# A change to a kernel

A Trainium2 kernel in raw Bass. Each change is traced through the code before it is run; then its result is given, and at the end why.

## The inputs

From the reference program:

~~~python
kernel_name = 'mk_adj_preln_d1_adj_r2_a1c786'
_drawn_inputs = setup_inputs
def setup_inputs(seed: int=0):
    np.random.seed(seed)
    _w = jnp.asarray
    def _rec_inputs():
        import jax
        import jax.numpy as jnp
        _gk = jax.random.key(seed)
        x = -0.0005207 + 1.001 * jax.random.normal(jax.random.fold_in(_gk, 1), (8, 1024, 64), jnp.float32)
        _a = jax.random.bernoulli(jax.random.fold_in(_gk, 2), 0.0078125, (8, 1024, 1024))
        adj = _a.astype(jnp.int32)
        return (x, adj)
    x, adj = _rec_inputs()
    def _L0_gnn_setup():
        import jax, jax.numpy as jnp
        import numpy as np
        B, M, D, H, NBT = (128, 128, 64, 8, 5)
        NEG_SLOPE = 0.2
        key = jax.random.key(seed)
        ks = jax.random.split(key, 10)
        s = 1.0 / np.sqrt(D)
        sp = 1.0 / np.sqrt(D * H)
        return {'atom_embeddings': jax.random.normal(ks[0], (B, M, D), dtype=jnp.float32), 'edges': jax.random.randint(ks[1], (B, M, M), 0, NBT, dtype=jnp.int32), 'Wq': jax.random.normal(ks[2], (D, D * H), dtype=jnp.float32) * s, 'bq': jnp.zeros((D * H,), dtype=jnp.float32), 'Wk': jax.random.normal(ks[3], (D, D * H), dtype=jnp.float32) * s, 'bk': jnp.zeros((D * H,), dtype=jnp.float32), 'Wv': jax.random.normal(ks[4], (D, D * H), dtype=jnp.float32) * s, 'bv': jnp.zeros((D * H,), dtype=jnp.float32), 'edge_bias': jax.random.normal(ks[5], (NBT, H), dtype=jnp.float32) * 0.1, 'Wp': jax.random.normal(ks[6], (D * H, D), dtype=jnp.float32) * sp, 'bp': jnp.zeros((D,), dtype=jnp.float32)}
    _L0_gnn_all = _L0_gnn_setup()
    _L0_gnn_in = {k: v for k, v in _L0_gnn_all.items() if k in ('Wq', 'bq', 'Wk', 'bk', 'Wv', 'bv', 'edge_bias', 'Wp', 'bp')}
    del _L0_gnn_all
    return {'x': x, 'adj': adj, 'L0_gnn_Wq': _L0_gnn_in['Wq'], 'L0_gnn_bq': _L0_gnn_in['bq'], 'L0_gnn_Wk': _L0_gnn_in['Wk'], 'L0_gnn_bk': _L0_gnn_in['bk'], 'L0_gnn_Wv': _L0_gnn_in['Wv'], 'L0_gnn_bv': _L0_gnn_in['bv'], 'L0_gnn_edge_bias': _L0_gnn_in['edge_bias'], 'L0_gnn_Wp': _L0_gnn_in['Wp'], 'L0_gnn_bp': _L0_gnn_in['bp']}
def setup_inputs(seed=0):
    import zlib
    import numpy as np
    out = dict(_drawn_inputs(seed))
    spreads = {'L0_gnn_bq': (0.0, 0.8),
     'L0_gnn_bk': (0.0, 0.8),
     'L0_gnn_bv': (0.0, 0.1),
     'L0_gnn_bp': (0.0, 0.1)}
    factors = {'L0_gnn_edge_bias': 6.929}
    for name, (base, spread) in spreads.items():
        noise = np.random.default_rng([zlib.crc32(name.encode()), seed]).standard_normal(out[name].shape)
        drawn = base * np.exp(spread * noise) if base else spread * noise
        out[name] = jnp.asarray(drawn.astype(out[name].dtype))
    for name, factor in factors.items():
        out[name] = (out[name] * factor).astype(out[name].dtype)
    return out
~~~

## The kernel

This version passes the check below. Parts that the changes do not touch are left out, as marked.

~~~python
from contextlib import ExitStack
import concourse.bass as bass
from concourse import mybir
ALU = mybir.AluOpType
ACT = mybir.ActivationFunctionType
AX_X = mybir.AxisListType.X
F32 = mybir.dt.float32
F32R = mybir.dt.float32r
BF16 = mybir.dt.bfloat16
I32 = mybir.dt.int32
P = 128
NEG = -(2.0 ** 100)
LEAST = -3.0e38
EPS = 1e-5
def preln_graph_attention(nc, x, adj, Wq, bq, Wk, bk, Wv, bv, edge_bias, Wp, bp, out):
    B, M, D = x.shape
    H = edge_bias.shape[1]
    assert (D, H, M % (8 * P)) == (64, 8, 0) and M == 1024
    TILES = B * M // P
    TPG = M // P
# ... lines 21 to 29 stand in the diff
    adj_tiles = adj.rearrange("b (t p) n -> (b t) p n", p=P)
    with ExitStack() as ctx:
        def sb(name, shape, dt=F32):
# ... lines 33 to 44 stand in the diff
        out_const = sb("out_const", [P, D])
# ... lines 46 to 68 stand in the diff
                         for i in range(3))
        bq_col, bk_col, bv_col, bqk = (temp[:, 2816 + 4 * i:2820 + 4 * i] for i in range(4))
        bp_row = temp[0:1, 2832:2896]
        eb_row = temp[0:1, 2896:2904].rearrange("p (c a) -> p a c", a=2)
        ones = temp[:, 2944:3072]
        wp_bv = temp[:, 3072:3328].rearrange("p (c d) -> p c d", c=PAIRS)
        head_const = temp[:, 3328:3336]
        h_doubled = temp[:, 4096:6144].rearrange("p (s t a d) -> p s t a d", s=4, t=MT, a=2)
        row_sum = temp[:, 3392:3456]
        row_var = temp[:, 3456:3520]
        row_std = temp[:, 3520:3584]
        row_rstd = temp[:, 3584:3648]
        u_parts = sb("u_parts", [P, H], F32R)
        bank = [ctx.enter_context(nc.psum_tensor(f"bank{i}", [P, 1024 if i < 2 else 512], F32)) for i in range(6)]
        score_banks = bank[0:2]
        turn_banks = bank[2:4]
        o_bank = bank[4]
        misc = bank[5]
# ... lines 87 to 90 left out
        ones_ready = sem("ones_ready")
# ... lines 92 to 94 left out
        h_ready = sem("h_ready")
# ... lines 96 to 100 left out
        folded = sem("folded")
        h_doubled_ready = sem("h_doubled_ready")
        h_turned = sem("h_turned")
        h_hi = sem("h_hi")
# ... lines 105 to 110 stand in the diff
        v_copied = sem("v_copied")
        q_products = sem("q_products")
        q_hi = sem("q_hi")
# ... lines 114 to 130 stand in the diff
        out_products = sem("out_products")
        res_ready = sem("res_ready")
# ... lines 133 to 140 stand in the diff
            for i in range(2):
                sp.dma_start(x_all[:, 32 * i:32 * i + 32, :], x_tiles[:, 32 * i:32 * i + 32, :]).then_inc(x_in[i], 16)
            for dst, src in ((wq_in, Wq), (wk_in, Wk), (wv_in, Wv),
                             (wp_in, Wp.rearrange("(c p) d -> p c d", p=P))):
                sp.dma_start(dst, src).then_inc(weights_in, 16)
            for dst, src in ((bq_col, bq), (bk_col, bk), (bv_col, bv)):
                with nc.allow_non_contiguous_dma(reason="three vectors of 512"):
                    sp.dma_start(dst, src.rearrange("(c p) -> p c", p=P)).then_inc(weights_in, 16)
            sp.dma_start(bp_row, bp.rearrange("(a d) -> a d", a=1)).then_inc(weights_in, 16)
            sp.dma_start(temp[0:1, 2896:2904], edge_bias[1:2, :]).then_inc(weights_in, 16)
# ... lines 151 to 174 stand in the diff
        def _(pool):
            nc.gpsimd.memset(ident[:, :], 0.0).then_inc(ident_zero, 1)
            pool.wait_ge(ident_zero, 1)
# ... lines 178 to 184 stand in the diff
                pool.nop(nofuse=True)
                nc.gpsimd.tensor_scalar(masks[:, t, :], adj_in[:, t % 2, :], 1.0, 0.0, ALU.min, ALU.max)\
                    .then_inc(clamped, 1)
                pool.wait_ge(clamped, k + 1)
# ... lines 189 to 198 stand in the diff
                    pool.wait_ge(h_turned, k - 3)
# ... lines 200 to 215 stand in the diff
            pe.wait_ge(ident_ready, 1)
            for src, dst, c0 in ((wq_in, turn_banks[0], 0), (wk_in, turn_banks[0], 256), (wv_in, turn_banks[1], 0)):
                for c in range(PAIRS):
                    last = pe.transpose(dst[:, c0 + D * c:c0 + D * c + D], src[:, P * c:P * c + P], ident[0:D, 0:D])
            last.then_inc(w_turned, 1)
            pe.wait_ge(wT_ready, 3)
            pe.wait_ge(ones_ready, 1)
            pe.wait_ge(bias_products, PAIRS + 1)
            for a in range(2):
                rows = slice(D * a, D * a + D)
                first, second = score_banks[a][:, 0:512], score_banks[a][:, 512:1024]
# ... lines 227 to 234 left out
                last = pe.matmul(sums, ones[0:1, :], eb_row[:, a, :], start=False, stop=True)
            last.then_inc(fold_ready, 1)
# ... lines 237 to 239 left out
            pe.matmul(turn_banks[0][:, 0:D], ones[0:1, :], bp_row, start=False, stop=True).then_inc(fold_ready, 1)
            pe.wait_ge(h_ready, 2)
            pe.wait_ge(folded, 6)
            def turn_h(k):
                if k >= 4:
                    pe.wait_ge(h_lo, k - 3)
                pe.wait_ge(h_doubled_ready, 2 * k + 2)
                dst = score_banks[k % 4 // 2][:, 512 * (k % 2):512 * (k % 2) + 512]
                for t in range(MT):
                    last = pe.transpose(dst[:, P * t:P * t + P],
                                        h_doubled[:, k % 4, t].rearrange("p a d -> p (a d)"), ident[:, :])
                last.then_inc(h_turned, 1)
            def beta_block(k):
# ... lines 253 to 345 stand in the diff
                t = slice(32 * i, 32 * i + 32)
                act.wait_ge(ln_step, 2 * i + 2)
                nc.scalar.activation(x_sq[:, t, :], x_all[:, t, :], ACT.Square).then_inc(squares_ready, 1)
# ... lines 349 to 352 left out
            u_hi = u_parts[0:D, :].rearrange("p (c a) -> p a c", a=2)
            for a in range(2):
                nc.scalar.activation(g_hi[:, a], score_banks[a][0:D, 0:256].rearrange("p (c d) -> p c d", d=D),
                                     ACT.Copy, scale=QSCALE).then_inc(hi_weights, 1)
                nc.scalar.activation(u_hi[:, a], score_banks[a][0:D, 256:260], ACT.Copy, scale=QSCALE)\
# ... lines 358 to 420 stand in the diff
                t = slice(32 * i, 32 * i + 32)
                dve.wait_ge(x_in[i], 16)
                nc.vector.tensor_reduce(row_sum[:, t], x_all[:, t, :], AX_X, ALU.add).then_inc(ln_step, 1)
                dve.wait_ge(ln_step, 2 * i + 1)
                nc.vector.scalar_tensor_tensor(x_all[:, t, :], row_sum[:, t].unsqueeze(2).to_broadcast([P, 32, D]),
                                               -1.0 / D, x_all[:, t, :], ALU.mult, ALU.add).then_inc(ln_step, 1)
            dve.wait_ge(squares_ready, 2)
            nc.vector.tensor_reduce(row_sum, x_sq, AX_X, ALU.add).then_inc(bias_products, 1)
            dve.wait_ge(weights_in, 16 * 9)
            dve.wait_ge(bias_products, 1)
            nc.vector.tensor_scalar(row_var, row_sum, 1.0 / D, EPS, ALU.mult, ALU.add).then_inc(ln_step, 1)
# ... lines 432 to 436 left out
            for dst, src in ((wqT, turn_banks[0][:, 0:256]), (wkT, turn_banks[0][:, 256:512]),
                             (wvT, turn_banks[1][:, 0:256])):
                nc.vector.tensor_copy(dst, src.rearrange("p (c d) -> p c d", d=D)).then_inc(wT_ready, 1)
            dve.wait_ge(std_ready, 1)
            nc.vector.reciprocal(row_rstd, row_std).then_inc(ln_step, 1)
            dve.wait_ge(ln_step, 6)
            for i in range(2):
                t = slice(32 * i, 32 * i + 32)
                nc.vector.scalar_tensor_tensor(h_rows[:, t, :], x_all[:, t, :], 0.0,
                                               row_rstd[:, t].unsqueeze(2).to_broadcast([P, 32, D]),
                                               ALU.max, ALU.mult).then_inc(h_ready, 1)
# ... lines 448 to 452 left out
            for a in range(2):
                rows = slice(D * a, D * a + D)
                first, second = score_banks[a][:, 0:512], score_banks[a][:, 512:1024]
                nc.vector.scalar_tensor_tensor(g_lo[:, a], first[0:D, 0:256].rearrange("p (c d) -> p c d", d=D),
                                               QSCALE, g_hi[:, a].bitcast(F32), ALU.mult, ALU.subtract)
                nc.vector.scalar_tensor_tensor(u_lo[:, a], first[0:D, 256:260], QSCALE, u_hi[:, a].bitcast(F32),
                                               ALU.mult, ALU.subtract).then_inc(folded, 1)
                nc.vector.tensor_copy(vp[rows, :, :], second[rows, 0:256].rearrange("p (c d) -> p c d", d=D))
                nc.vector.tensor_scalar(q_bias[rows, :], second[rows, 256:260], QSCALE, None, ALU.mult)\
                    .then_inc(folded, 1)
                nc.vector.tensor_copy(head_const.rearrange("p (c a) -> p a c", a=2)[:, a],
                                      (o_bank, misc)[a][:, 0:PAIRS])
# ... lines 465 to 471 stand in the diff
            for k in range(2 * B):
                last = nc.vector.tensor_tensor(beta[:, 32 * k:32 * k + 32].rearrange("p (h t) -> p h t", h=H),
# ... lines 474 to 551 stand in the diff
    import numpy as _np
    import concourse.bacc as _bacc
    from concourse import mybir as _mybir
# ... lines 555 to 557 left out
    for name in _INS:
        a = _np.ascontiguousarray(inputs[name])
        arrays[f"in_{name}_dram"] = a
        args.append(nc.dram_tensor(f"in_{name}_dram", a.shape, _mybir.dt.from_np(a.dtype), kind="ExternalInput").ap())
# ... lines 562 to 566 left out
~~~

## The check

Each version is built for the chip and then run in the instruction-level simulator with its race detector on. The run must end, and the outputs must be finite and agree with the reference within bounds. A version can fail by a data race, a semaphore race, a deadlock, NaN or inf, wrong values, a read of memory that it has not written, or a refusal by the build. The simulator fills memory that was never written with NaN and refuses most reads of bytes that still belong to an earlier tile.

## Change 1, to the kernel above

~~~diff
--- before.py
+++ after.py
@@ -21,9 +21,12 @@
     MT = TPG // 2
     BLK = MT * P
     PAIRS = H // 2
-    GPB = 2 * H
-    LAG = 3
+    UNITS = 2 * H * MT
     QSCALE = 1.0 / 8.0
+    RELU, Y, TURN, EXP = 3, 4, 5, 6
+    PV, O_COPY, DEN, DEN_INV, ROWS, NORM, PAIR, PROJECT, FINAL = 15, 22, 21, 22, 23, 24, 25, 26, 27
+    QT = 5
+    K0 = 20
     x_tiles = x.rearrange("b (t p) d -> p (b t) d", p=P)
     x_blocks = x.rearrange("b (k t p) d -> (b k) p t d", p=P, t=MT)
     out_blocks = out.rearrange("b (k t p) d -> (b k) p t d", p=P, t=MT)
@@ -33,12 +36,12 @@
             return ctx.enter_context(nc.sbuf_tensor(name, shape, dt))
         def sem(name):
             return ctx.enter_context(nc.semaphore(name))
-        h_twice_hi = sb("h_twice_hi", [P, B * M], F32R)
-        h_twice_lo = sb("h_twice_lo", [P, B * M], F32R)
-        h_rows = sb("h_rows", [P, TILES, D])
-        v_ones = sb("v_ones", [P, TPG, D + 1])
-        beta = sb("beta", [P, 4 * TILES * 2])
-        beta_quarter = sb("beta_quarter", [P, 4 * TILES * 2])
+        h_twice_hi = sb("h_twice_hi", [P, 2 * M], F32R)
+        h_twice_lo = sb("h_twice_lo", [P, 2 * M], F32R)
+        v_next = sb("v_next", [P, TPG, D])
+        v_now = sb("v_now", [P, TPG, D])
+        ones_col = sb("ones_col", [P, 1])
+        beta = sb("beta", [P, B * UNITS])
         g_parts = sb("g_parts", [P, H * D], F32R)
         q_bias = sb("q_bias", [P, PAIRS])
         vp = sb("vp", [P, PAIRS, D])
@@ -46,23 +49,29 @@
         ident = sb("ident", [P, P])
         w = sb("w", [P, 8, M])
         r = sb("r", [P, 2, M])
-        pt = sb("pt", [P, 2, TPG, BLK])
+        pt = sb("pt", [P, 2, 2, TPG, BLK])
+        sum4 = sb("sum4", [P, TPG // 2, BLK])
+        sum2 = sb("sum2", [P, TPG // 4, BLK])
+        sum1 = sb("sum1", [P, 2, BLK])
         masks = sb("masks", [P, TPG, M], BF16)
         adj_in = sb("adj_in", [P, 2, M], I32)
-        qt = sb("qt", [P, 2, BLK], F32R)
-        o_copy = sb("o_copy", [D + 1, BLK])
-        o_norm = sb("o_norm", [P, MT, 2, D])
+        qt = sb("qt", [P, 2, 2, BLK], F32R)
+        o_copy = sb("o_copy", [P, BLK])
+        o_norm = sb("o_norm", [P, MT, 2 * D])
         o_turned = sb("o_turned", [P, PAIRS, BLK])
         x_res = sb("x_res", [P, 2, MT, D])
         out_rows = sb("out_rows", [P, 2, MT, D])
         wmax = sb("wmax", [P, 2, MT])
-        vmax = sb("vmax", [P, MT])
-        vmax_leaky = sb("vmax_leaky", [P, MT])
-        shift = sb("shift", [P, MT])
-        den_inv = sb("den_inv", [P, MT])
+        shift_neg = sb("shift_neg", [P, MT])
+        shift = sb("shift", [P, 2, MT])
+        den_inv = sb("den_inv", [P, MT * 2])
+        h_store = nc.dram_tensor("h_store", (P, TILES, D), F32, kind="Internal").ap()
+        hi_store = nc.dram_tensor("hi_store", (P, B * M), F32, kind="Internal").ap()
+        lo_store = nc.dram_tensor("lo_store", (P, B * M), F32, kind="Internal").ap()
         x_all = w[:, 0:4, :].rearrange("p s (t d) -> p (s t) d", d=D)
         x_sq = w[:, 4:8, :].rearrange("p s (t d) -> p (s t) d", d=D)
-        temp = pt[:, :, :, :].rearrange("p s t m -> p (s t m)")
+        temp = pt[:, :, :, :, :].rearrange("p s a t m -> p (s a t m)")
+        h_rows = temp[:, 8192:12288].rearrange("p (t d) -> p t d", d=D)
         wq_in, wk_in, wv_in = (temp[0:D, 512 * i:512 * i + 512] for i in range(3))
         wp_in = temp[:, 1536:1792].rearrange("p (c d) -> p c d", c=PAIRS)
         wqT, wkT, wvT = (temp[:, 2048 + 256 * i:2304 + 256 * i].rearrange("p (c d) -> p c d", c=PAIRS)
@@ -105,6 +114,10 @@
         h_lo = sem("h_lo")
         beta_products = sem("beta_products")
         beta_ready = sem("beta_ready")
+        h_stored = sem("h_stored")
+        parts_stored = [sem(f"parts_stored{i}") for i in range(4)]
+        parts_in = sem("parts_in")
+        v_in = sem("v_in")
         adj_landed = [sem(f"adj_landed{i}") for i in range(2)]
         clamped = sem("clamped")
         masks_ready = sem("masks_ready")
@@ -114,17 +127,19 @@
         q_lo = sem("q_lo")
         scores_ready = sem("scores_ready")
         scores_taken = sem("scores_taken")
-        vmax_ready = sem("vmax_ready")
-        leaky_ready = sem("leaky_ready")
+        neg_ready = sem("neg_ready")
         shift_ready = sem("shift_ready")
         relu_ready = sem("relu_ready")
         y_ready = sem("y_ready")
         y_turned = sem("y_turned")
         probs_ready = sem("probs_ready")
+        pair_sums = sem("pair_sums")
+        key_sums = sem("key_sums")
         pv_done = sem("pv_done")
         o_copied = sem("o_copied")
+        den_products = sem("den_products")
+        den_ready = sem("den_ready")
         o_rows = sem("o_rows")
-        den_ready = sem("den_ready")
         o_normed = sem("o_normed")
         pair_turned = sem("pair_turned")
         pair_copied = sem("pair_copied")
@@ -133,8 +148,10 @@
         out_ready = sem("out_ready")
         x_res_in = [sem(f"x_res_in{i}") for i in range(2)]
         out_done = [sem(f"out_done{i}") for i in range(2)]
-        def graph_of(b, g):
-            return (b, g) if g < GPB else ((b + 1) % B, g - GPB)
+        def graph_of(b, k):
+            return (b, k) if k < UNITS else ((b + 1) % B, k - UNITS)
+        def later(count, least=1):
+            return not isinstance(count, int) or count >= least
         block = ctx.enter_context(nc.Block())
         @block.sync
         def _(sp):
@@ -151,24 +168,56 @@
             for half in range(2):
                 sp.dma_start(x_res[:, half], x_blocks[half]).then_inc(x_res_in[half], 16)
             def load_adj(b, src_b, t):
-                k = TPG * b + t
-                if not isinstance(k, int) or k >= 2:
-                    sp.wait_ge(masks_ready, k - 1)
+                i = TPG * b + t
+                if later(i, 2):
+                    sp.wait_ge(masks_ready, i - 1)
                 sp.dma_start(adj_in[:, t % 2, :], adj_tiles[bass.ds(TPG * src_b + t, 1)].rearrange("a p n -> (a p) n"))\
                     .then_inc(adj_landed[t % 2], 16)
-            for t in range(TPG):
+            def load_parts(slot, src_b):
+                for dst, src in ((h_twice_hi, hi_store), (h_twice_lo, lo_store)):
+                    sp.dma_start(dst[:, bass.ds(M * slot, M)].bitcast(F32), src[:, bass.ds(M * src_b, M)]).then_inc(parts_in, 16)
+            def load_v(src_b):
+                sp.dma_start(v_next[:, :, :], h_store[:, bass.ds(TPG * src_b, TPG), :]).then_inc(v_in, 16)
+            for t in range(2):
+                load_adj(0, 0, t)
+            sp.wait_ge(h_ready, 2)
+            sp.dma_start(h_store, h_rows).then_inc(h_stored, 16)
+            for k in range(2 * B):
+                sp.wait_ge(h_lo, k + 1)
+                sp.dma_start(hi_store[:, BLK * k:BLK * k + BLK], h_twice_hi[:, BLK * (k % 4):BLK * (k % 4) + BLK].bitcast(F32))\
+                    .then_inc(parts_stored[k % 4], 16)
+                sp.dma_start(lo_store[:, BLK * k:BLK * k + BLK], h_twice_lo[:, BLK * (k % 4):BLK * (k % 4) + BLK].bitcast(F32))\
+                    .then_inc(parts_stored[k % 4], 16)
+            sp.wait_ge(h_stored, 16)
+            load_v(0)
+            for i in range(4):
+                sp.wait_ge(parts_stored[i], 32 * 2 * B // 4)
+            sp.wait_ge(beta_products, 2 * B)
+            load_parts(0, 0)
+            for t in range(2, TPG):
                 load_adj(0, 0, t)
             with sp.Fori(0, B) as b:
                 nxt = (b + 1) % B
                 for half in range(2):
-                    for t in range(MT * half, MT * half + MT):
-                        load_adj(b + 1, nxt, t)
+                    load_adj(b + 1, nxt, MT * half)
+                    load_adj(b + 1, nxt, MT * half + 1)
+                    if half == 0:
+                        sp.wait_ge(scores_ready, UNITS * b + 1)
+                        load_parts(nxt % 2, nxt)
+                        sp.wait_ge(v_copied, b + 1)
+                        load_v(nxt)
+                        load_adj(b + 1, nxt, 2)
+                        load_adj(b + 1, nxt, 3)
                     sp.wait_ge(out_ready, 2 * b + half + 1)
                     sp.dma_start(out_blocks[bass.ds(2 * b + half, 1)].rearrange("a p t d -> p (a t) d"),
                                  out_rows[:, half]).then_inc(out_done[half], 16)
                     sp.wait_ge(out_done[half], 16 * b + 16)
                     sp.dma_start(x_res[:, half], x_blocks[bass.ds(2 * nxt + half, 1)]
                                  .rearrange("a p t d -> p (a t) d")).then_inc(x_res_in[half], 16)
+                    if half == 0:
+                        continue
+                    load_adj(b + 1, nxt, 6)
+                    load_adj(b + 1, nxt, 7)
             for half in range(2):
                 sp.wait_ge(x_res_in[half], 16 * (B + 1))
         @block.gpsimd
@@ -178,7 +227,7 @@
             nc.gpsimd.affine_select(out=ident[:, :], in_=ident[:, :], compare_op=ALU.not_equal, fill=1.0, base=0,
                                     pattern=[[-1, P]], channel_multiplier=1).then_inc(ident_ready, 1)
             nc.gpsimd.memset(ones, 1.0).then_inc(ones_ready, 1)
-            nc.gpsimd.memset(v_ones[:, :, D:D + 1], 1.0).then_inc(ones_ready, 1)
+            nc.gpsimd.memset(ones_col[:, :], 1.0).then_inc(ones_ready, 1)
             def make_mask(b, t):
                 k = TPG * b + t
                 pool.wait_ge(adj_landed[t % 2], 16 * (MT * b + t // 2 + 1))
@@ -189,10 +238,21 @@
                 pool.nop(nofuse=True)
                 nc.gpsimd.tensor_scalar(masks[:, t, :], masks[:, t, :], -1.0, -NEG, ALU.add, ALU.mult)\
                     .then_inc(masks_ready, 1)
-            def copy_v(src_b):
-                nc.gpsimd.tensor_copy(v_ones[:, :, 0:D], h_rows[:, bass.ds(TPG * src_b, TPG), :]).then_inc(v_copied, 1)
-            for t in range(TPG):
-                make_mask(0, t)
+            def copy_v(b):
+                pool.wait_ge(v_in, 16 * b + 16)
+                pool.nop(nofuse=True)
+                nc.gpsimd.tensor_copy(v_now[:, :, :], v_next[:, :, :]).then_inc(v_copied, 1)
+            def sum_keys(b, p, a):
+                i = 2 * (PAIRS * 2 * b + p) + a
+                probs = pt[:, p % 2, a, :, :]
+                pool.wait_ge(probs_ready, 2 * MT * i + 2 * MT)
+                nc.gpsimd.tensor_tensor(sum4[:, :, :], probs[:, 0:4, :], probs[:, 4:8, :], ALU.add).then_inc(pair_sums, 1)
+                pool.wait_ge(pair_sums, 2 * i + 1)
+                nc.gpsimd.tensor_tensor(sum2[:, :, :], sum4[:, 0:2, :], sum4[:, 2:4, :], ALU.add).then_inc(pair_sums, 1)
+                if later(i, 2):
+                    pool.wait_ge(den_products, i // 2 if isinstance(i, int) else PAIRS * 2 * b + p)
+                pool.wait_ge(pair_sums, 2 * i + 2)
+                nc.gpsimd.tensor_tensor(sum1[:, a, :], sum2[:, 0, :], sum2[:, 1, :], ALU.add).then_inc(key_sums, 1)
             for k in range(2 * B):
                 pool.wait_ge(h_ready, k // B + 1)
                 if k >= 4:
@@ -200,16 +260,22 @@
                 for a in range(2):
                     nc.gpsimd.tensor_copy(h_doubled[:, k % 4, :, a, :], h_rows[:, MT * k:MT * k + MT, :])\
                         .then_inc(h_doubled_ready, 1)
+            for t in range(TPG):
+                make_mask(0, t)
             copy_v(0)
             with pool.Fori(0, B) as b:
-                pool.wait_ge(scores_taken, 64 * b + 32)
-                for t in range(MT):
-                    make_mask(b + 1, t)
-                pool.wait_ge(scores_taken, 64 * b + 64)
+                for p in range(2 * PAIRS):
+                    sum_keys(b, p, 0)
+                    if p in (4, 5):
+                        pool.wait_ge(scores_taken, UNITS * b + UNITS // 2)
+                        make_mask(b + 1, 2 * (p - 4))
+                        make_mask(b + 1, 2 * (p - 4) + 1)
+                    sum_keys(b, p, 1)
+                pool.wait_ge(scores_taken, UNITS * b + UNITS)
                 for t in range(MT, TPG):
                     make_mask(b + 1, t)
-                pool.wait_ge(pv_done, GPB * b + GPB)
-                copy_v((b + 1) % B)
+                pool.wait_ge(pv_done, 2 * PAIRS * (b + 1))
+                copy_v(b + 1)
         @block.tensor
         def _(pe):
             pe.wait_ge(weights_in, 16 * 9)
@@ -253,93 +319,115 @@
                 pe.wait_ge(h_lo, k + 1)
                 for t in range(MT * k, MT * k + MT):
                     dst = turn_banks[1][:, H * t:H * t + H]
-                    pe.matmul(dst, h_twice_hi[:, P * t:P * t + P], u_parts[:, :], start=True, stop=False)
-                    last = pe.matmul(dst, h_twice_lo[:, P * t:P * t + P], u_parts[:, :], start=False, stop=True)
+                    rows = slice(P * (t % 16), P * (t % 16) + P)
+                    pe.matmul(dst, h_twice_hi[:, rows], u_parts[:, :], start=True, stop=False)
+                    last = pe.matmul(dst, h_twice_lo[:, rows], u_parts[:, :], start=False, stop=True)
                 last.then_inc(beta_products, 1)
             for k in range(2 * B + 2):
                 if k < 2 * B:
                     turn_h(k)
                 if k >= 2:
                     beta_block(k - 2)
-            pe.wait_ge(beta_ready, 2 * B + 1)
-            def scores(b, g, mt):
-                u = 4 * (GPB * b + g) + mt
-                gb, gg = graph_of(b, g)
-                pe.wait_ge(q_lo, GPB * b + g + 1)
-                if not isinstance(u, int) or u >= 2:
+            pe.wait_ge(beta_ready, 2 * B)
+            def scores(b, k):
+                u = UNITS * b + k
+                gb, kk = graph_of(b, k)
+                p, a, mt = kk // 8, kk // MT % 2, kk % MT
+                if kk == 0:
+                    pe.wait_ge(parts_in, 32 * (b + k // UNITS) + 32)
+                if kk % MT == 0:
+                    pe.wait_ge(q_lo, 4 * PAIRS * b + k // MT + 1)
+                if later(u, 2):
                     pe.wait_ge(scores_taken, u - 1)
                 for j in range(2):
-                    dst = score_banks[mt % 2][:, 512 * j:512 * j + 512]
-                    stat = qt[:, g % 2, P * mt:P * mt + P]
-                    pe.matmul(dst, stat, h_twice_hi[:, bass.ds(M * gb + 512 * j, 512)], start=True, stop=False)
-                    last = pe.matmul(dst, stat, h_twice_lo[:, bass.ds(M * gb + 512 * j, 512)], start=False, stop=True)
+                    dst = score_banks[k % 2][:, 512 * j:512 * j + 512]
+                    stat = qt[:, p % 2, a, P * mt:P * mt + P]
+                    keys = bass.ds(M * (gb % 2) + 512 * j, 512)
+                    pe.matmul(dst, stat, h_twice_hi[:, keys], start=True, stop=False)
+                    last = pe.matmul(dst, stat, h_twice_lo[:, keys], start=False, stop=True)
                 last.then_inc(scores_ready, 1)
-            def project_q(b, g):
-                gb, gg = graph_of(b, g)
-                half, c = gg // H, gg % H // 2
-                for n, part in enumerate((h_twice_hi, h_twice_lo)):
+            def project_q(b, k):
+                gb, kk = graph_of(b, k)
+                half, c = kk // (UNITS // 2), kk // 8 % PAIRS
+                if kk == 0:
+                    pe.wait_ge(parts_in, 32 * (b + k // UNITS) + 32)
+                for i, part in enumerate((h_twice_hi, h_twice_lo)):
                     last = pe.matmul(misc[:, :], g_parts[:, P * c:P * c + P],
-                                     part[:, bass.ds(M * gb + BLK * half, BLK)], start=(n == 0), stop=(n == 1))
+                                     part[:, bass.ds(M * (gb % 2) + BLK * half, BLK)], start=(i == 0), stop=(i == 1))
                 last.then_inc(q_products, 1)
-            def step(b, g, mt):
-                n = GPB * b + g
-                scores(b, g + (mt == MT - 1), (mt + 1) % MT)
-                if g >= 1:
-                    u = 4 * (n - 1) + mt
-                    pe.wait_ge(y_ready, u + 1)
-                    for j in range(2):
-                        if not isinstance(u, int) or u >= 1:
-                            pe.wait_ge(probs_ready, 2 * (u - 1) + j + 1)
-                        for t in range(MT):
-                            last = pe.transpose(turn_banks[j][:, P * t:P * t + P],
-                                                w[:, 4 * ((g - 1) % 2) + mt, P * (MT * j + t):P * (MT * j + t) + P],
-                                                ident[:, :])
-                        last.then_inc(y_turned, 1)
-                if g >= 2 and mt >= 1:
-                    if mt == 1:
-                        pe.wait_ge(probs_ready, 8 * (n - 2) + 8)
-                        if not isinstance(n, int) or n >= 3:
-                            pe.wait_ge(o_copied, n - 2)
-                        if g % GPB == 2:
-                            pe.wait_ge(v_copied, b + (g == GPB + 2) + 1)
-                    for t in ((0, 1), (2, 3, 4), (5, 6, 7))[mt - 1]:
-                        last = pe.matmul(o_bank[0:D + 1, :], v_ones[:, t, :], pt[:, g % 2, t, :],
-                                         start=(t == 0), stop=(t == TPG - 1))
-                    if mt == MT - 1:
+            def turn_y(b, k):
+                u = UNITS * b + k
+                pe.wait_ge(y_ready, u + 1)
+                for j in range(2):
+                    if later(u, 1):
+                        pe.wait_ge(probs_ready, 2 * (u - 1) + j + 1)
+                    for t in range(MT):
+                        last = pe.transpose(turn_banks[j][:, P * t:P * t + P],
+                                            w[:, k % 8, P * (MT * j + t):P * (MT * j + t) + P], ident[:, :])
+                    last.then_inc(y_turned, 1)
+            def step(b, k):
+                pairs = 2 * PAIRS * b
+                scores(b, k + 1)
+                if k >= TURN:
+                    turn_y(b, k - TURN)
+                since = k - PV
+                if since >= 0 and since % 8 < 7:
+                    p, s = since // 8, since % 8
+                    if s == 0:
+                        pe.wait_ge(probs_ready, 16 * (pairs + p) + 16)
+                        if later(pairs + p, 1):
+                            pe.wait_ge(o_copied, pairs + p)
+                        if p % (2 * PAIRS) == 0:
+                            pe.wait_ge(v_copied, b + p // (2 * PAIRS) + 1)
+                    for t in ((0, 1) if s == 0 else (s + 1,)):
+                        for a in range(2):
+                            last = pe.matmul(o_bank[D * a:D * a + D, :], v_now[:, t, :], pt[:, p % 2, a, t, :],
+                                             start=(t == 0), stop=(t == TPG - 1))
+                    if s == 6:
                         last.then_inc(pv_done, 1)
-                if g >= LAG and mt == 0:
-                    pe.wait_ge(o_copied, n - 2)
-                    pe.wait_ge(q_lo, n + 1 if g % 2 else n + 2)
+                if k >= PAIR and (k - PAIR) % 8 == 0:
+                    pe.wait_ge(o_normed, pairs + (k - PAIR) // 8 + 1)
                     for t in range(MT):
-                        last = pe.transpose(misc[:, (D + 1) * t:(D + 1) * t + D + 1], o_copy[:, P * t:P * t + P],
-                                            ident[0:D + 1, 0:D + 1])
-                    last.then_inc(o_rows, 1)
-                if g % 2 == 1 and mt == 1:
-                    if g >= LAG:
-                        pe.wait_ge(o_normed, n - 2)
-                    project_q(b, g + 1)
-                if g % 2 == 0 and g >= LAG and mt == 1:
-                    pe.wait_ge(o_normed, n - 2)
-                    for t in range(MT):
-                        last = pe.transpose(misc[:, P * t:P * t + P], o_norm[:, t, :, :].rearrange("p a d -> p (a d)"),
-                                            ident[:, :])
+                        last = pe.transpose(misc[:, P * t:P * t + P], o_norm[:, t, :], ident[:, :])
                     last.then_inc(pair_turned, 1)
-                if g in (GPB // 2 + 2, GPB + 2) and mt == 2:
-                    pe.wait_ge(pair_copied, H * b + (g - 2) // 2)
+                if k >= PROJECT and (k - PROJECT) % 32 == 24:
+                    pe.wait_ge(pair_copied, pairs + (k - PROJECT) // 8 + 1)
                     for t in range(MT):
                         for c in range(PAIRS):
                             last = pe.matmul(misc[:, D * t:D * t + D], o_turned[:, c, P * t:P * t + P], vp[:, c, :],
                                              start=(c == 0), stop=(c == PAIRS - 1))
                     last.then_inc(out_products, 1)
+                if (k + QT) % 8 == 0:
+                    done = (k + QT) // 8 - 4
+                    if k - PAIR >= 0:
+                        pe.wait_ge(pair_copied, pairs + done + 1)
+                    if k - PROJECT >= 24:
+                        pe.wait_ge(out_ready, 2 * b + (k - PROJECT + 8) // 32)
+                    project_q(b, k + QT)
+                if k >= DEN and (k - DEN) % 8 == 0:
+                    p = (k - DEN) // 8
+                    pe.wait_ge(key_sums, 2 * (pairs + p) + 2)
+                    pe.wait_ge(q_lo, 2 * (pairs + (k + QT) // 8) + 2)
+                    for t in range(MT):
+                        for a in range(2):
+                            last = pe.matmul(misc[:, 2 * t + a:2 * t + a + 1], sum1[:, a, P * t:P * t + P], ones_col[:, :],
+                                             start=True, stop=True)
+                    last.then_inc(den_products, 1)
+                if k >= ROWS and (k - ROWS) % 8 == 0:
+                    p = (k - ROWS) // 8
+                    pe.wait_ge(o_copied, pairs + p + 1)
+                    pe.wait_ge(den_ready, pairs + p + 1)
+                    for t in range(MT):
+                        last = pe.transpose(misc[:, P * t:P * t + P], o_copy[:, P * t:P * t + P], ident[:, :])
+                    last.then_inc(o_rows, 1)
+            pe.wait_ge(parts_in, 32)
             project_q(0, 0)
-            scores(0, 0, 0)
-            for g in range(LAG):
-                for mt in range(MT):
-                    step(0, g, mt)
+            scores(0, 0)
+            for k in range(K0):
+                step(0, k)
             with pe.Fori(0, B) as b:
-                for g in range(LAG, LAG + GPB):
-                    for mt in range(MT):
-                        step(b, g, mt)
+                for k in range(K0, K0 + UNITS):
+                    step(b, k)
         @block.scalar
         def _(act):
             for i in range(2):
@@ -358,63 +446,66 @@
                     .then_inc(hi_weights, 1)
             for k in range(2 * B):
                 act.wait_ge(h_turned, k + 1)
-                nc.scalar.activation(h_twice_hi[:, BLK * k:BLK * k + BLK],
+                if k >= 4:
+                    act.wait_ge(parts_stored[k % 4], 32 * (k // 4))
+                    act.wait_ge(beta_products, k - 3)
+                nc.scalar.activation(h_twice_hi[:, BLK * (k % 4):BLK * (k % 4) + BLK],
                                      score_banks[k % 4 // 2][:, 512 * (k % 2):512 * (k % 2) + 512], ACT.Copy)\
                     .then_inc(h_hi, 1)
-            def q_hi_part(b, g, a):
-                n = GPB * b + g
-                gb, gg = graph_of(b, g)
-                c = gg % H // 2
-                act.wait_ge(q_products, (GPB // 2) * b + g // 2 + 1)
-                if not isinstance(n, int) or n >= 2:
-                    act.wait_ge(scores_ready, 4 * (n - 2 + a) + 4)
-                rows = slice(D * a, D * a + D)
-                nc.scalar.activation(qt[0:D, a, :], misc[rows, :], ACT.Identity, bias=q_bias[rows, c:c + 1])\
-                    .then_inc(q_hi, 1)
-            def step(b, g, mt):
-                n = GPB * b + g
-                if g >= 1:
-                    u = 4 * (n - 1) + mt
-                    gb, gg = graph_of(b, g - 1)
-                    if not isinstance(u, int) or u >= 2:
-                        act.wait_ge(y_ready, u - 1)
-                    act.wait_ge(scores_taken, u + 1)
-                    nc.scalar.activation(r[:, mt % 2, :], w[:, 4 * ((g - 1) % 2) + mt, :], ACT.Relu,
-                                         bias=beta[:, bass.ds(4 * (GPB * gb + gg) + mt, 1)], scale=4.0)\
-                        .then_inc(relu_ready, 1)
-                ge, me = (g - 1, mt - 1) if mt else (g - 2, MT - 1)
-                if ge >= 0:
-                    ne = GPB * b + ge
-                    u = 4 * ne + me
-                    if me == 0 and (not isinstance(ne, int) or ne >= 2):
-                        act.wait_ge(pv_done, ne - 1)
-                    for j in range(2):
-                        act.wait_ge(y_turned, 2 * u + j + 1)
-                        nc.scalar.activation(pt[:, ge % 2, MT * j:MT * j + MT, P * me:P * me + P],
-                                             turn_banks[j][:, :].rearrange("p (t m) -> p t m", t=MT),
-                                             ACT.Exp, scale=0.8).then_inc(probs_ready, 1)
-                if g % 2 == 1 and mt in (1, 3):
-                    q_hi_part(b, g + 1, mt // 2)
-                if g >= LAG and mt == 0:
-                    act.wait_ge(pv_done, n - 2)
-                    if not isinstance(n, int) or n >= 4:
-                        act.wait_ge(o_rows, n - 3)
-                    nc.scalar.activation(o_copy[:, :], o_bank[0:D + 1, :], ACT.Copy).then_inc(o_copied, 1)
-                if g % 2 == 0 and g >= LAG and mt == 1:
-                    c = (g - 4) // 2 % PAIRS
-                    act.wait_ge(pair_turned, (GPB // 2) * b + (g - 2) // 2)
-                    nc.scalar.activation(o_turned[:, c, :], misc[:, :], ACT.Copy).then_inc(pair_copied, 1)
-            for a in range(2):
-                if a == 0:
-                    act.wait_ge(folded, 6)
-                q_hi_part(0, 0, a)
-            for g in range(LAG):
-                for mt in range(MT):
-                    step(0, g, mt)
+            def q_hi_parts(b, k):
+                gb, kk = graph_of(b, k)
+                c = kk // 8 % PAIRS
+                act.wait_ge(q_products, 2 * PAIRS * b + k // 8 + 1)
+                for a in range(2):
+                    rows = slice(D * a, D * a + D)
+                    nc.scalar.activation(qt[0:D, kk // 8 % 2, a, :], misc[rows, :], ACT.Identity,
+                                         bias=q_bias[rows, c:c + 1]).then_inc(q_hi, 1)
+            def relu(b, k):
+                u = UNITS * b + k
+                gb, kk = graph_of(b, k)
+                if later(u, 2):
+                    act.wait_ge(y_ready, u - 1)
+                act.wait_ge(scores_taken, u + 1)
+                nc.scalar.activation(r[:, k % 2, :], w[:, k % 8, :], ACT.Relu,
+                                     bias=beta[:, bass.ds(UNITS * gb + kk, 1)], scale=4.0).then_inc(relu_ready, 1)
+            def exp(b, k):
+                u = UNITS * b + k
+                p, a, mt = k // 8, k // MT % 2, k % MT
+                if k % 8 == 0 and later(2 * PAIRS * b + p, 2):
+                    act.wait_ge(pv_done, 2 * PAIRS * b + p - 1)
+                    act.wait_ge(key_sums, 2 * (2 * PAIRS * b + p - 1))
+                for j in range(2):
+                    act.wait_ge(y_turned, 2 * u + j + 1)
+                    nc.scalar.activation(pt[:, p % 2, a, MT * j:MT * j + MT, P * mt:P * mt + P],
+                                         turn_banks[j][:, :].rearrange("p (t m) -> p t m", t=MT),
+                                         ACT.Exp, scale=0.8).then_inc(probs_ready, 1)
+            def step(b, k):
+                pairs = 2 * PAIRS * b
+                if k >= RELU:
+                    relu(b, k - RELU)
+                if k >= EXP:
+                    exp(b, k - EXP)
+                if (k - 1 + QT) % 8 == 0:
+                    q_hi_parts(b, k - 1 + QT)
+                if k >= O_COPY and (k - O_COPY) % 8 == 0:
+                    p = (k - O_COPY) // 8
+                    act.wait_ge(pv_done, pairs + p + 1)
+                    if later(pairs + p, 1):
+                        act.wait_ge(o_rows, pairs + p)
+                    nc.scalar.activation(o_copy[:, :], o_bank[:, :], ACT.Copy).then_inc(o_copied, 1)
+                if k >= PAIR and (k - PAIR) % 8 == 0:
+                    p = (k - PAIR) // 8
+                    act.wait_ge(pair_turned, pairs + p + 1)
+                    if p % PAIRS == 0 and later(2 * b + p // PAIRS, 1):
+                        act.wait_ge(out_products, 2 * b + p // PAIRS)
+                    nc.scalar.activation(o_turned[:, p % PAIRS, :], misc[:, :], ACT.Copy).then_inc(pair_copied, 1)
+            act.wait_ge(folded, 6)
+            q_hi_parts(0, 0)
+            for k in range(K0):
+                step(0, k)
             with act.Fori(0, B) as b:
-                for g in range(LAG, LAG + GPB):
-                    for mt in range(MT):
-                        step(b, g, mt)
+                for k in range(K0, K0 + UNITS):
+                    step(b, k)
         @block.vector
         def _(dve):
             for i in range(2):
@@ -465,7 +556,7 @@
             nc.vector.tensor_copy(out_const[:, :], turn_banks[0][:, 0:D]).then_inc(folded, 2)
             for k in range(2 * B):
                 dve.wait_ge(h_hi, k + 1)
-                cols = slice(BLK * k, BLK * k + BLK)
+                cols = slice(BLK * (k % 4), BLK * (k % 4) + BLK)
                 nc.vector.tensor_tensor(h_twice_lo[:, cols], score_banks[k % 4 // 2][:, 512 * (k % 2):512 * (k % 2) + 512],
                                         h_twice_hi[:, cols].bitcast(F32), ALU.subtract).then_inc(h_lo, 1)
             dve.wait_ge(beta_products, 2 * B)
@@ -474,78 +565,84 @@
                                                turn_banks[1][:, 32 * k:32 * k + 32].rearrange("p (t h) -> p h t", h=H),
                                                head_const.unsqueeze(2).to_broadcast([P, H, MT]), ALU.add)
                 last.then_inc(beta_ready, 1)
-            dve.wait_ge(beta_ready, 2 * B)
-            nc.vector.tensor_scalar(beta_quarter[:, :], beta[:, :], 0.25, None, ALU.mult).then_inc(beta_ready, 1)
-            def q_lo_part(b, g, a):
-                gb, gg = graph_of(b, g)
-                c = gg % H // 2
-                rows = slice(D * a, D * a + D)
-                dve.wait_ge(q_hi, GPB * b + g + a + 1)
-                nc.vector.scalar_tensor_tensor(qt[D:P, a, :], misc[rows, :], q_bias[rows, c:c + 1],
-                                               qt[0:D, a, :].bitcast(F32), ALU.add, ALU.subtract).then_inc(q_lo, 1)
-            def step(b, g, mt):
-                n = GPB * b + g
-                u = 4 * n + mt
-                gb, gg = graph_of(b, g)
-                half = gg // H
-                if gg % H == 0:
-                    dve.wait_ge(masks_ready, TPG * (b + g // GPB) + MT * half + mt + 1)
-                if not isinstance(n, int) or n >= 2:
+            def q_lo_parts(b, k):
+                gb, kk = graph_of(b, k)
+                c = kk // 8 % PAIRS
+                for a in range(2):
+                    rows = slice(D * a, D * a + D)
+                    dve.wait_ge(q_hi, 2 * (2 * PAIRS * b + k // 8) + a + 1)
+                    nc.vector.scalar_tensor_tensor(qt[D:P, kk // 8 % 2, a, :], misc[rows, :], q_bias[rows, c:c + 1],
+                                                   qt[0:D, kk // 8 % 2, a, :].bitcast(F32), ALU.add, ALU.subtract)\
+                        .then_inc(q_lo, 1)
+            def take_scores(b, k):
+                u = UNITS * b + k
+                gb, kk = graph_of(b, k)
+                t = MT * (kk // (UNITS // 2)) + kk % MT
+                if kk % (UNITS // 2) < MT:
+                    dve.wait_ge(masks_ready, TPG * (b + k // UNITS) + t + 1)
+                if later(u, 8):
                     dve.wait_ge(y_turned, 2 * (u - 8) + 2)
                 dve.wait_ge(scores_ready, u + 1)
                 dve.nop(nofuse=True)
-                nc.vector.tensor_tensor_reduce(w[:, 4 * (g % 2) + mt, :], score_banks[mt % 2][:, :],
-                                               masks[:, MT * half + mt, :], 0.25, LEAST, ALU.add, ALU.max,
-                                               wmax[:, g % 2, mt:mt + 1]).then_inc(scores_taken, 1)
-                if g >= 1:
-                    gb, gg = graph_of(b, g - 1)
-                    if mt == 0:
-                        cols = bass.ds(4 * (GPB * gb + gg), MT)
-                        dve.wait_ge(scores_taken, 4 * n)
-                        nc.vector.scalar_tensor_tensor(vmax[:, :], wmax[:, (g - 1) % 2, :], 4.0, beta[:, cols],
-                                                       ALU.mult, ALU.add).then_inc(vmax_ready, 1)
-                        dve.wait_ge(vmax_ready, n)
-                        nc.vector.scalar_tensor_tensor(vmax_leaky[:, :], vmax[:, :], 5.0, vmax[:, :],
-                                                       ALU.mult, ALU.max).then_inc(leaky_ready, 1)
-                        dve.wait_ge(leaky_ready, n)
-                        if not isinstance(n, int) or n >= 2:
-                            dve.wait_ge(y_ready, 4 * (n - 1))
-                        nc.vector.scalar_tensor_tensor(shift[:, :], vmax_leaky[:, :], -0.25, beta_quarter[:, cols],
-                                                       ALU.mult, ALU.add).then_inc(shift_ready, 1)
+                nc.vector.tensor_tensor_reduce(w[:, k % 8, :], score_banks[k % 2][:, :], masks[:, t, :], 0.25, LEAST,
+                                               ALU.add, ALU.max, wmax[:, k // MT % 2, k % MT:k % MT + 1])\
+                    .then_inc(scores_taken, 1)
+            def step(b, k):
+                pairs = 2 * PAIRS * b
+                g = k // MT - 1
+                n = UNITS // MT * b + g
+                if k % MT == 0 and k >= MT:
+                    gb, kk = graph_of(b, k - MT)
+                    dve.wait_ge(scores_taken, MT * n + MT)
+                    if later(n, 1):
                         dve.wait_ge(shift_ready, n)
-                    dve.wait_ge(relu_ready, 4 * (n - 1) + mt + 1)
-                    y = w[:, 4 * ((g - 1) % 2) + mt, :]
-                    nc.vector.scalar_tensor_tensor(y, y, shift[:, mt:mt + 1], r[:, mt % 2, :], ALU.add, ALU.add)\
-                        .then_inc(y_ready, 1)
-                if g >= LAG and mt == 0:
-                    rows = misc[:, 0:(D + 1) * MT].rearrange("p (t d) -> p t d", t=MT)
-                    dve.wait_ge(o_rows, n - 2)
-                    nc.vector.reciprocal(den_inv[:, :].unsqueeze(2), rows[:, :, D:D + 1]).then_inc(den_ready, 1)
-                    dve.wait_ge(den_ready, n - 2)
-                    nc.vector.tensor_tensor(o_norm[:, :, (g - LAG) % 2, :], rows[:, :, 0:D],
-                                            den_inv[:, :].unsqueeze(2).to_broadcast([P, MT, D]), ALU.mult)\
+                    nc.vector.scalar_tensor_tensor(shift_neg[:, :], wmax[:, g % 2, :], -5.0,
+                                                   beta[:, bass.ds(UNITS * gb + kk, MT)], ALU.mult, ALU.subtract)\
+                        .then_inc(neg_ready, 1)
+                take_scores(b, k)
+                if k % MT == 0 and k >= MT:
+                    dve.wait_ge(neg_ready, n + 1)
+                    nc.vector.scalar_tensor_tensor(shift[:, g % 2, :], wmax[:, g % 2, :], -1.0, shift_neg[:, :],
+                                                   ALU.mult, ALU.min).then_inc(shift_ready, 1)
+                if k >= Y:
+                    ky = k - Y
+                    dve.wait_ge(relu_ready, UNITS * b + ky + 1)
+                    if ky % MT == 0:
+                        dve.wait_ge(shift_ready, n + 1)
+                    y = w[:, ky % 8, :]
+                    nc.vector.scalar_tensor_tensor(y, y, shift[:, ky // MT % 2, ky % MT:ky % MT + 1], r[:, ky % 2, :],
+                                                   ALU.add, ALU.add).then_inc(y_ready, 1)
+                if (k - 1 + QT) % 8 == 0:
+                    q_lo_parts(b, k - 1 + QT)
+                if k >= DEN_INV and (k - DEN_INV) % 8 == 0:
+                    dve.wait_ge(den_products, pairs + (k - DEN_INV) // 8 + 1)
+                    nc.vector.reciprocal(den_inv[:, :], misc[:, 0:2 * MT]).then_inc(den_ready, 1)
+                if k >= NORM and (k - NORM) % 8 == 0:
+                    p = (k - NORM) // 8
+                    dve.wait_ge(den_ready, pairs + p + 1)
+                    dve.wait_ge(o_rows, pairs + p + 1)
+                    nc.vector.tensor_tensor(o_norm[:, :, :].rearrange("p t (a d) -> p (t a) d", a=2),
+                                            misc[:, :].rearrange("p (i d) -> p i d", d=D),
+                                            den_inv[:, :].unsqueeze(2).to_broadcast([P, 2 * MT, D]), ALU.mult)\
                         .then_inc(o_normed, 1)
-                if g % 2 == 1 and mt in (1, 3):
-                    q_lo_part(b, g + 1, mt // 2)
-                if g in (GPB // 2 + 2, GPB + 2) and mt == 3:
-                    half = g // GPB
+                if k >= FINAL - 2 and (k - FINAL + 2) % 32 == 24:
+                    half = (k - FINAL + 2) // 32
                     dve.wait_ge(x_res_in[half], 16 * b + 16)
                     nc.vector.tensor_tensor(x_res[:, half], x_res[:, half],
                                             out_const[:, :].unsqueeze(1).to_broadcast([P, MT, D]), ALU.add)\
                         .then_inc(res_ready, 1)
+                if k >= FINAL and (k - FINAL) % 32 == 24:
+                    half = (k - FINAL) // 32
                     dve.wait_ge(res_ready, 2 * b + half + 1)
                     dve.wait_ge(out_products, 2 * b + half + 1)
                     nc.vector.tensor_tensor(out_rows[:, half], misc[:, 0:D * MT].rearrange("p (t d) -> p t d", t=MT),
                                             x_res[:, half], ALU.add).then_inc(out_ready, 1)
-            for a in range(2):
-                q_lo_part(0, 0, a)
-            for g in range(LAG):
-                for mt in range(MT):
-                    step(0, g, mt)
+            q_lo_parts(0, 0)
+            for k in range(K0):
+                step(0, k)
             with dve.Fori(0, B) as b:
-                for g in range(LAG, LAG + GPB):
-                    for mt in range(MT):
-                        step(b, g, mt)
+                for k in range(K0, K0 + UNITS):
+                    step(b, k)
 _INS = ["x", "adj", "L0_gnn_Wq", "L0_gnn_bq", "L0_gnn_Wk", "L0_gnn_bk", "L0_gnn_Wv", "L0_gnn_bv",
         "L0_gnn_edge_bias", "L0_gnn_Wp", "L0_gnn_bp"]
 def kernel(**inputs):
~~~

### Trace

1. The hunks in order.
- Constants: `UNITS` = 64, stage offsets (`PV` 15, `O_COPY` 22, `DEN` 21, `DEN_INV` 22, `ROWS` 23, `NORM` 24, `PAIR` 25, `PROJECT` 26, `FINAL` 27), `QT` 5, `K0` 20.
- Buffers: `h_twice_hi/lo` become two-graph rings; `v_next`, `v_now`, `ones_col`, `sum4/2/1`; `pt`, `qt` doubled; DRAM stores; `h_rows` moves into `temp`.
- Semaphores: `h_stored`, `parts_stored`, `parts_in`, `v_in`, `neg_ready`, `pair_sums`, `key_sums`, `den_products`.
- SP: stores, reloads, adjacency loads split around the output DMAs.
- Pool: `sum_keys`, `copy_v` from `v_next`, masks moved.
- PE, ACT, DVE: steps per unit, pairs of heads through `o_bank` and `misc`.

2. Space. Rings 16384, `v_next`+`v_now` 4096, `ones_col` 4, `beta` 2048, `g_parts` 2048, `q_bias` 16, `vp` 1024, `out_const` 256, `ident` 512: 26388. With `w` 32768, `r` 8192, `pt` 65536, sums 16384, masks 16384, `adj_in` 8192, `qt` 8192, `o_copy` and `o_norm` 4096, `o_turned` 8192, `x_res` and `out_rows` 4096: 198420 bytes plus small tiles. The limit is about 212992, so it fits.

3. Does `h_rows` survive in `temp[:, 8192:12288]`? That is `pt` slot 1, first written by `exp(0, 8)`. SP waits `h_stored` 16 before `load_v(0)` and `load_parts(0, 0)`; PE waits `parts_in` 32 before the first `project_q`. Every exp follows that. Pool's reads precede `h_turned`. Ordered.

4. Setup ring. ACT at k=4 overwrites slot 0 after `parts_stored[0]` ≥ 32 and `beta_products` ≥ 1: both stores of block 0 and its beta matmuls. Stores of block 4 are issued only after `h_lo` 5, so no later increment can meet that wait. The final wait is 32·2·8//4 = 128, four blocks of 32. The DMAs are F32 on both sides, so no cast falls on SP. `beta_block(k-4)` comes before `turn_h(k-1)`, so there is no cycle here.

5. Graph ring. `load_parts(nxt % 2, nxt)` follows `scores_ready` 64b+1. PE matmuls complete in order, so every read of graph b-1 is finished. PE waits 32·(graph+1), and the next load cannot be issued before that wait has passed. Ordered.

6. Shift algebra. Old: -0.25·max(5v, v) + beta/4 with v = 4w + beta, which is min(-5w - beta, -w). New: `shift_neg` = -5w - beta, then min with -w. Equal. Is `shift[:, g % 2]` overwritten while y reads it? At k = 4g+4, `take_scores` has waited `y_turned` for unit 4g-4, which follows all y of group g-2. Closed.

7. `misc`, steps 19 to 27: `project_q` at 19, q parts at 20, DEN at 21 waits `q_lo` 2·3+2 = 8, reciprocal at 22, ROWS at 23 waits `den_ready`, NORM at 24, PAIR at 25 waits `o_normed`, `project_q` at 27 waits `pair_copied` 1. At 51 it also waits `out_ready` 1. Columns 2t+a match `den_inv`. No two users overlap.

8. Pool sums. `sum1` for pair n waits `den_products` n. ACT's exp into a reused slot waits `pv_done` and `key_sums` of pair n-2. `sum2` is rewritten after a wait on the next `sum4`, a later instruction than the `sum1` that read it; each core works on its own partitions in sequence, and completion joins all cores. No fault is shown.

9. First half of the adjacency loads, b=0. SP loads t=0,1, then parts and v, then t=2 after `masks_ready` 9 and t=3 after 10. Pool makes masks (1,0) and (1,1) at p=4, (1,2) and (1,3) at p=5. SP then waits `out_ready` 1, given by DVE at k=51. Nothing before k=51 needs more masks than these. This half moves.

10. Second half, b=0. SP runs `load_adj(b + 1, nxt, 4)` and 5, then `sp.wait_ge(out_ready, 2 * b + half + 1)`, which is 2, and only after the output and `x_res` DMAs `load_adj(b + 1, nxt, 6)` and 7. Pool, after its pair loop, runs `for t in range(MT, TPG): make_mask(b + 1, t)`, then `wait_ge(pv_done, 8)`, then `copy_v(1)`. Can Pool pass t=6?

11. `make_mask(1, 6)` waits `adj_landed[0]` ≥ 16·(4·1+3+1) = 128. Loads on slot 0 so far: four for graph 0 (64) and t=0, 2, 4 of graph 1, giving 112. The missing 16 come from `load_adj(1, 1, 6)`, behind `out_ready` 2. So `copy_v(1)`, and with it `v_copied` 2, sits behind `out_ready` 2.

12. Who raises `out_ready` to 2? Only FINAL in DVE. `k >= FINAL and (k - FINAL) % 32 == 24` holds at k=51 and k=83 in an iteration, and never in the prologue. The second increment is at k=83 and waits `out_products` 2, which PE gives at PROJECT, k=82 ((82-26)%32 = 24).

13. What does PE need before k=82? At k=79, since = 64, p = 8, s = 0, and `if p % (2 * PAIRS) == 0: pe.wait_ge(v_copied, b + p // (2 * PAIRS) + 1)` waits for 0+1+1 = 2. Only `copy_v(0)` has run, so `v_copied` is 1. `v_in` does not block: `load_v(1)` was issued in half 0.

14. The cycle: PE k=79 waits `v_copied` 2; Pool stands at mask (1,6) before that copy; SP must pass `out_ready` 2 before loading t=6; DVE k=83 waits `out_products` 2 from PE k=82, behind k=79. All four streams take their waits in program order, so timing cannot open it. Could another path raise `adj_landed[0]` or `v_copied`? Only `load_adj` and `copy_v` increment them, and both are in these streams.

15. Rest: `o_turned` is reused only after `out_products`, and `o_copy` only after `o_rows`. `x_res` is reloaded after `out_ready`. None of these fails before k=79 of the first loop trip.

16. No earlier race, NaN or build refusal follows from the printed lines. The four-way wait in step 14 is certain in the first iteration on every schedule. The forecast is that the run stops in a deadlock, with PE waiting for `v_copied` 2.

Verdict before the run: it deadlocks (chance of passing: 4 in 100).

### Result

The version deadlocked.

~~~text
DeadlockException: Deadlock detected!
simulate(): machine quiescent with 23 timeline(s) still parked — deadlock:
  Core 0: PL waits for SP, SP waits for DVE, DVE waits for PE, PE waits for PL.
  The program has branches, so an instruction said to be still to come may never run.
  Core 0: PL is stuck at I-821 (EventSemaphore, just before kernel.py:235): adj_landed0 (Sem129) is 112 and must be >= 128. SP I-158 (DMACopy, kernel.py:174) adds 16 on each pass of its loop, and SP is stuck in that loop at I-6666; 3 more instructions would add to it.
  Core 0: SP is stuck at I-6666 (FusedRegOps, just before kernel.py:212): out_ready (Sem157) is 1 and must be >= 2. DVE I-6026 (TensorTensor, kernel.py:638) adds 1 on each pass of its loop, and DVE is stuck in that loop at I-6590; 1 more instruction would add to it.
  Core 0: DVE
~~~

## Trying a fix

Steps 10 to 14 already found this fault. PL's line, `adj_landed0` 112 against 128, is mask (1,6) short of the t=6 load; SP's line, `out_ready` 1 against 2, is the wait in front of that load. The message is cut after "DVE". Loads 6 and 7 must precede that wait.

~~~diff
--- before.py
+++ after.py
@@ -207,6 +207,6 @@
                         sp.wait_ge(v_copied, b + 1)
                         load_v(nxt)
-                        load_adj(b + 1, nxt, 2)
-                        load_adj(b + 1, nxt, 3)
+                    load_adj(b + 1, nxt, MT * half + 2)
+                    load_adj(b + 1, nxt, MT * half + 3)
                     sp.wait_ge(out_ready, 2 * b + half + 1)
                     sp.dma_start(out_blocks[bass.ds(2 * b + half, 1)].rearrange("a p t d -> p (a t) d"),
@@ -215,8 +215,4 @@
                     sp.dma_start(x_res[:, half], x_blocks[bass.ds(2 * nxt + half, 1)]
                                  .rearrange("a p t d -> p (a t) d")).then_inc(x_res_in[half], 16)
-                    if half == 0:
-                        continue
-                    load_adj(b + 1, nxt, 6)
-                    load_adj(b + 1, nxt, 7)
             for half in range(2):
                 sp.wait_ge(x_res_in[half], 16 * (B + 1))
~~~

Loads 6 and 7 now wait only for masks 4 and 5 of the next graph, which Pool makes after `scores_taken` 64b+64. Pool can then reach `copy_v` once PE gives the eighth `pv_done` at k=77, before k=79 needs it. Load order and counts stay the same, and no buffer grows. The remaining risk is a race or wrong value that the deadlock hid in the large rewrite; the printed `misc`, ring and sum orders show none. Chance of passing: 85 in 100.

The patched version passed the check.

The pass confirms that no deadlock remains and that nothing else fails this check; the patched version was not run on a chip. It cures the fault and adds no wait. It gives up the change's placement of loads 6 and 7 behind the second output and `x_res` DMAs. "wait only for masks 4 and 5" omits that SP also passes the first half's `out_ready` and `out_done` waits first. "Loads 6 and 7 must precede that wait" is too strict: by the code, moving `copy_v` with its `pv_done` wait ahead of masks 4 to 7 would also open the ring (not run).

## Why change 1 failed

The deciding rule is that streams which take their waits in program order cannot leave a closed ring of unmet waits, whatever the timing. It comes from the code. The debugging page of the Trainium skill names unsatisfiable semaphore waits as a cause of hangs, so a chip would hang too (not run). Before the change SP also waited on `out_ready`, but it issued all four loads of the half first, which kept Pool's path to `copy_v` open.

The trace in hindsight. The forecast was right, and by the real cause; steps 10 to 14 decided it. The patched version's pass fits the closures of steps 3 to 9 and 15 (ring reuse, `misc` turns, Pool sums) as far as the check goes; it settles nothing about a chip. The trace named no second fault and none showed, and no step of the finding rested on a left-out line.

To carry over. When loads in an in-order DMA stream are moved behind a wait for a late result, follow every consumer of those loads, including later work on the same engine such as a copy queued after the masks, and check that none of it feeds that result.
